# A change to a kernel

A Trainium2 kernel in raw Bass. Each change is traced through the code before it is run; then its result is given, and at the end why.

## The inputs

From the reference program:

~~~python
kernel_name = 'mk_gnn_resnorm_d2_gnn_r8_a1c2d4'
~~~

The reference program's inputs, by name, type and shape:

~~~text
x: float32 [6250, 128]
src: int32 [106250]
dst: int32 [106250]
edge_attr_128: float32 [106250, 128]
L0_gnn_W: float32 [256, 384]
L0_gnn_b: float32 [256]
L0_gnn_gamma: float32 [256]
L0_gnn_beta: float32 [256]
L1_gnn_W1: float32 [128, 64]
L1_gnn_b1: float32 [64]
L1_gnn_W2: float32 [64, 128]
L1_gnn_b2: float32 [128]
L1_gnn_gamma: float32 [128]
L1_gnn_beta: float32 [128]
~~~

## The kernel

This version passes the check below. Parts that the changes do not touch are left out, as marked.

~~~python
from contextlib import ExitStack
import concourse.bass as bass
from concourse import mybir
ALU = mybir.AluOpType
ACT = mybir.ActivationFunctionType
AX_X = mybir.AxisListType.X
F32 = mybir.dt.float32
BF16 = mybir.dt.bfloat16
I32 = mybir.dt.int32
I16 = mybir.dt.int16
F16 = mybir.dt.float16
PE_ENGINE = mybir.EngineType.PE
DVE_ENGINE = mybir.EngineType.DVE
SP_ENGINE = mybir.EngineType.SP
ACT_ENGINE = mybir.EngineType.Activation
P = 128
N_NODES, N_EDGES, H = 6250, 106250, 128
Z = 2 * H
BLOCKS = -(-N_NODES // P)
ROWS = BLOCKS * P
LAST = N_NODES - (BLOCKS - 1) * P
T_IN = N_EDGES // P
TAIL = N_EDGES - P * T_IN
T_ALL = T_IN + 1
G_IN = 10
N_GROUPS_IN = T_IN // G_IN
G = 8
SLOTS = -(-((N_EDGES + 2 * -(-BLOCKS // 2) * P) // P) // (2 * G)) * (2 * G)
N_GROUPS = SLOTS // G
HALF = SLOTS // 2
REC = H + 2
BN_EPS = 1e-5
LN_EPS = 1e-5
# ... lines 34 to 40 stand in the diff
    if not isinstance(value, int) or value > 0:
        eng.wait_ge(semaphore, value)
def settle(eng, turns):
    eng.sem_inc(turns, 1)
def groups(eng, front, back, n, slots, lag=1, head=None):
    def turn(g, s, use):
        if not isinstance(g, int) or g < n:
            front(g, s, use)
        if back is not None and not (isinstance(g, int) and g < lag):
            back(g - lag, (s - lag) % slots, use if s >= lag else use - 1)
    head = head or 2 * slots
    for g in range(head):
        turn(g, g % slots, g // slots + 1)
    with eng.Fori(head // slots, n // slots) as it:
        for s in range(slots):
            turn(slots * it + s, s, it + 1)
    if back is not None:
        for g in range(n, n + lag):
            turn(g, g % slots, g // slots + 1)
def build(nc, x, src, dst, edge, W, bias, gamma0, beta0, W1, b1, W2, b2, gamma1, beta1, out):
    ctx = ExitStack()
    with ctx:
        def sb(name, shape, dt):
            return ctx.enter_context(nc.sbuf_tensor(name, shape, dt))
        def sem(name):
            return ctx.enter_context(nc.semaphore(name))
        rec_rows = nc.dram_tensor("rec_d", ((SLOTS + BLOCKS) * P, REC), F32).ap()
# ... lines 68 to 75 stand in the diff
        ident = sb("ident", [P, P], F32)
        identb = sb("identb", [P, P], BF16)
        ones = sb("ones", [P, P], F32)
# ... lines 79 to 85 stand in the diff
        row0 = sb("row0", [P, P], F32)
        blk_row = sb("blk_row", [1, 3, P * 7], I32)
        srcloc = sb("srcloc", [P, SLOTS], F32)
        l1_loc = sb("l1_loc", [P, SLOTS], F32)
        l1_idx = sb("l1_idx", [P, SLOTS], I32)
        weT = sb("weT", [P, Z], F32)
        stat = sb("stat", [P, 16], F32)
        bn_s = stat[:, 0:2]
        bn_t = stat[:, 2:4]
        ARENA = 39560
        arena = sb("arena", [P, ARENA], F32)
        cursor = [0]
        def fresh(at=0):
            cursor[0] = at
        def tmp(shape, dt):
            n = 1
            for s in shape:
                n *= s
            words = n if dt in (F32, I32) else -(-n // 2)
            v = arena[:, cursor[0]:cursor[0] + words]
            cursor[0] += words
            assert cursor[0] <= ARENA, cursor[0]
            if dt != F32:
                v = v.bitcast(dt)
                if dt in (BF16, I16, F16):
                    v = v[:, 0:n]
            if len(shape) == 2:
                v = v.rearrange("p (a b) -> p a b", a=shape[0])
            elif len(shape) == 3:
                v = v.rearrange("p (a b c) -> p a b c", a=shape[0], b=shape[1])
            return v
# ... lines 117 to 121 left out
        BIG = float(2 ** 17)
        FILLED = 7
        IN_SLOTS = 3
        src_i = tmp([T_PAD], I32)
        dst_i = tmp([T_PAD], I32)
        loc1 = tmp([T_PAD], F32)
        row_i = tmp([T_PAD], I32)
        lane_f = tmp([T_PAD], F32)
        tile_f = tmp([T_PAD], F32)
        v_a = tmp([T_PAD], F32)
        v_b = tmp([T_PAD], F32)
        APARTS_AT = ARENA - BLOCKS * 3 * Z // 2
        aparts = arena[:, APARTS_AT:ARENA].bitcast(BF16).rearrange("p (b k z) -> p b k z", b=BLOCKS, k=3)
        early_at = cursor[0]
        w_sb = tmp([2, 3 * H], F32)
        wabT = tmp([2 * Z], F32)
        bias_bc = tmp([Z], F32)
        xT = tmp([2, P], F32)
        b_f = tmp([2, Z], F32)
        hi_s = tmp([T_PAD], F16)
        hi_d = tmp([T_PAD], F16)
        t_int = tile_f.bitcast(I32)
        PADS = SLOTS - T_ALL
        pad_rows = arena[:, ARENA - PADS * REC:ARENA]
        HB, HK = BLOCKS * G_IN, KEYS * G_IN
        hot_s = tmp([4, HB], BF16)
        hot_c = tmp([2, HK], BF16)
        hot_d = tmp([2, HK], BF16)
        not_first = tmp([HK], BF16)
        blkrep = tmp([HK], F16)
        tribig = tmp([P], BF16)
        onesb = tmp([P], BF16)
        minus = tmp([P], BF16)
# ... lines 155 to 161 stand in the diff
        blkf4, tile_id4, tile_i = tmp([7], F32), tmp([7], F32), tmp([7], I32)
        zeros = tmp([REC], F32)
        lane, lane_row, pad_dst, pad_row = tmp([1], I32), tmp([1], I32), tmp([1], I32), tmp([1], F32)
        pos10, pos_d = tmp([G_IN], F32), tmp([G_IN], F32)
        p_i, l_i, k_i = tmp([G_IN], I32), tmp([G_IN], I32), tmp([G_IN], I32)
        HOTS = 5
        list_at = cursor[0]
        hot_tile = tmp([HOTS, SLOTS], F16)
        tmp([3 * SLOTS - HOTS * SLOTS // 2], F32)
        chain = arena[:, list_at:list_at + 2 * HK].rearrange("p (a n) -> p a n", a=2)
        l_words = arena[:, list_at:list_at + 3 * SLOTS]
        assert list_at + 3 * SLOTS <= cursor[0]
        e_buf = tmp([IN_SLOTS, G_IN, REC], F32)
        e_idx = tmp([IN_SLOTS, G_IN], I32)
        t_buf = tmp([REC], F32)
        keep_at = cursor[0]
        PADS_FREE = BLOCKS - 2 - -(-PADS * REC * 2 // (3 * Z))
        fresh(early_at)
        off_lane = tmp([HOTS, P], F16)
        hot_lane = tmp([HOTS, 2, P], F16)
        fresh(keep_at)
        assert cursor[0] <= APARTS_AT, (cursor[0], APARTS_AT)
        s_const, s_ci, s_x, s_w = sem("const"), sem("const_int"), sem("x_loaded"), sem("w_loaded")
        s_sl0, s_dl0 = sem("src_loaded"), sem("dst_loaded")
        s_turn, s_sp_turn = sem("pool_turns"), sem("sync_turns")
# ... lines 187 to 218 left out
        def zero_last_tiles(eng, kind, blocks, there):
            for b0 in range(blocks.start, blocks.stop, 13):
                n = min(13, blocks.stop - b0)
                _, last = nc.values_load_multi_w_load_instructions(
                    last_tile[0:1, b0:b0 + n], engines=[kind], min_val=0, max_val=SLOTS - 1,
# ... lines 224 to 231 left out
        with nc.Block() as block:
            @block.sync
            def _(sp):
# ... lines 235 to 241 left out
                sp.dma_start(rec_d[:, T_ALL:SLOTS, :].rearrange("p t r -> p (t r)"), pad_rows).then_inc(s_tail0, 16)
# ... lines 243 to 253 left out
                sp.dma_start(x1_tab[0:ROWS, :].rearrange("(p b) f -> p (b f)", p=P), pad_rows[:, 0:BLOCKS * (H + 1)]).then_inc(s_blank, 16)
                sp.dma_start(x1_tab[PAD_ROW:PAD_ROW + P, :], pad_rows[:, 0:H + 1]).then_inc(s_blank, 16)
                with sp.Fori(1, N_GROUPS_IN // IN_SLOTS) as it:
                    for s in range(IN_SLOTS):
                        sp.wait_ge(s_es[s], it * (16 * G_IN))
                        settle(sp, s_sp_turn)
# ... lines 260 to 270 left out
            def _(pool):
# ... lines 272 to 276 left out
                nc.gpsimd.iota(blkrep, [[1, KEYS], [0, G_IN]], base=0, channel_multiplier=0,
# ... lines 278 to 287 left out
                nc.gpsimd.affine_select(out=tri[:], in_=ones[:], compare_op=ALU.is_gt, fill=0.0, base=0,
# ... lines 289 to 294 left out
                nc.gpsimd.iota(tile_id, [[1, 7]], base=0, channel_multiplier=7, allow_small_or_imprecise_dtypes=True).then_inc(s_const, 1)
# ... lines 296 to 298 left out
                def scatter(it1, s):
                    pool.wait_ge(s_el[s], it1 * 16)
                    pool.wait_ge(s_er[s], it1 * 3)
                    settle(pool, s_turn)
                    for k in range(G_IN):
                        nc.gpsimd.indirect_dma_start(rec_rows, bass.IndirectOffsetOnAxis(e_idx[:, s, k:k + 1], 0),
# ... lines 305 to 316 left out
                nc.gpsimd.indirect_dma_start(rec_rows, bass.IndirectOffsetOnAxis(row_i[0:TAIL, T_IN:T_ALL], 0),
# ... lines 318 to 322 left out
            def _(act):
# ... lines 324 to 347 left out
                def fill(g, s, used):
# ... lines 349 to 352 left out
                    nc.scalar.activation(e_buf[:, s, :, H:H + 1].bitcast(I32).rearrange("p g a -> p (g a)"), dst_i[:, cols], ACT.Copy).then_inc(s_er[s], 1)
# ... lines 354 to 371 left out
                nc.scalar.activation(t_buf[:, H:H + 1].bitcast(I32), dst_i[:, T_IN:T_ALL], ACT.Copy).then_inc(s_tr, 1)
# ... lines 373 to 413 left out
            def _(dve):
                n = [0]
                def after(ins):
                    n[0] += 1
                    ins.then_inc(s_kc, 1)
                    dve.wait_ge(s_kc, n[0])
                def hot(dest, hi, b):
                    n = dest.shape[1]
                    return nc.vector.tensor_tensor(by_col(dest), hi[:, bass.ds(b * G_IN, G_IN)].unsqueeze(1).broadcast_to([P, n // G_IN, G_IN]),
                                                   by_col(blkrep[:, 0:n]), ALU.is_equal)
                def chain_starts(places, counted, n):
                    upto, first = chain[:, 0, 0:n * G_IN], chain[:, 1, 0:n * G_IN]
                    after(nc.vector.tensor_tensor_scan(upto, not_first[:, 0:n * G_IN], counted, 0.0, ALU.mult, ALU.add))
                    after(nc.vector.tensor_tensor(first, upto, counted, ALU.subtract))
                    after(nc.vector.scalar_tensor_tensor(by_col(places), tstart[:, 0:n].unsqueeze(2).broadcast_to([P, n, G_IN]), float(P), by_col(first),
                                                         ALU.mult, ALU.add))
                def block_tiles(counted, n):
                    after(nc.vector.tensor_reduce(total[:, 0:n], by_col(counted), op=ALU.add, axis=AX_X))
                    after(nc.vector.tensor_scalar(tnum[:, 0:n], total[:, 0:n], 127.0, None, ALU.add))
                    after(nc.vector.tensor_scalar(tnum[:, 0:n], tnum[:, 0:n], 7, None, ALU.logical_shift_right))
                    after(nc.vector.tensor_scalar(tiles[:, 0:n], tnum[:, 0:n], 1.0, None, ALU.max))
                    after(nc.vector.tensor_tensor_scan(tend[:, 0:n], tiles[:, 0:n], tiles[:, 0:n], 0.0, ALU.add, ALU.bypass))
                    after(nc.vector.tensor_tensor(tstart[:, 0:n], tend[:, 0:n], tiles[:, 0:n], ALU.subtract))
                def blocks_of(ids, found, n):
                    for c in range(7):
                        last = nc.vector.tensor_scalar(tcmp[:, c, 0:n], tend[:, 0:n], ids[:, c:c + 1], None, ALU.is_le)
                    after(last)
                    after(nc.vector.tensor_reduce(found, tcmp[:, :, 0:n], op=ALU.add, axis=AX_X))
                    after(nc.vector.tensor_scalar(found, found, float(n - 1), None, ALU.min))
                def tile_blocks():
# ... lines 444 to 457 stand in the diff
                    after(nc.vector.tensor_copy(tile_id4, tile_i))
                    blocks_of(tile_id4, blkf4, BLOCKS)
                    nc.vector.tensor_tensor(blki[:, 2, :], blkf, blkf4, ALU.subtract).then_inc(s_blk, 1)
                def key(hi, ids):
                    after(nc.vector.tensor_scalar(t_int, ids, 7, None, ALU.logical_shift_right))
                    after(nc.vector.tensor_copy(hi, t_int))
                nc.vector.memset(pad_rows, 0.0).then_inc(s_pz, 1)
                dve.wait_ge(s_pz, 1)
                dve.wait_ge(s_lane0, 1)
                after(nc.vector.tensor_scalar(lane_row, lane, 15, None, ALU.bitwise_and))
                after(nc.vector.tensor_scalar(pad_dst, lane_row, float(N_NODES), None, ALU.add))
                nc.vector.tensor_copy(pad_rows.bitcast(I32).rearrange("p (t r) -> p t r", r=REC)[:, :, H], pad_dst.broadcast_to([P, PADS])).then_inc(s_pz, 1)
                dve.wait_ge(s_zero, 1)
                nc.vector.tensor_copy(zeros.bitcast(I32)[:, H:H + 1], pad_dst).then_inc(s_zero, 1)
                nc.vector.tensor_scalar(pad_row, lane, float(PAD_ROW), None, ALU.add)
                dve.wait_ge(s_sl0, 32)
                key(hi_s, src_i)
                dve.wait_ge(s_const, 9)
                for b in range(NB):
                    if b >= 4:
                        dve.wait_ge(s_cs, b - 3)
                    hot(hot_s[:, b % 4, :], hi_s, b).then_inc(s_hs, 1)
                    if b == 0:
                        after(nc.vector.scalar_tensor_tensor(tri[:], ident[:], BIG, tri[:], ALU.mult, ALU.add))
                        nc.vector.tensor_copy(tribig, tri[:]).then_inc(s_tri, 1)
# ... lines 483 to 488 left out
                after(nc.vector.tensor_scalar(total[:, 0:BLOCKS], tend[:, 0:BLOCKS], -1.0, 0.0, ALU.add, ALU.max))
# ... lines 490 to 496 left out
                after(nc.vector.tensor_scalar(v_a, src_i, float(EARLY_BLOCKS * P), float(PAIRS), ALU.is_ge, ALU.mult))
                after(nc.vector.tensor_tensor(hi_d, t_int, v_a, ALU.add))
                for b in range(NB):
# ... lines 500 to 510 left out
                    nc.vector.scalar_tensor_tensor(row_i[:, b * G_IN:(b + 1) * G_IN], l_i, float(SLOTS), k_i, ALU.mult, ALU.add).then_inc(s_row, 1)
                tile_blocks()
                windows()
                after(nc.vector.tensor_scalar(early_src, tend[:, EARLY_BLOCKS - 1:EARLY_BLOCKS], float(EARLY_TILES), None, ALU.is_le))
                dve.wait_ge(s_cd, NB)
                block_tiles(COUNT_D, KEYS)
                chain_starts(CHAIN_D, COUNT_D, KEYS)
# ... lines 518 to 526 left out
                dve.sem_inc(s_val, 1)
# ... lines 528 to 540 left out
                    nc.vector.tensor_scalar(k_i, p_i, 7, None, ALU.logical_shift_right).then_inc(s_card, 1)
                    dve.wait_ge(s_card, 4 * b + 3)
                    nc.vector.tensor_scalar(lane_f[:, cols], l_i, -1.0, -1.0, ALU.mult, ALU.add)
                    nc.vector.tensor_copy(tile_f[:, cols], k_i).then_inc(s_card, 1)
                def next_hot(b, s):
                    hot(hot_d[:, s, :], hi_d, b).then_inc(s_hd, 1)
                places(0)
                next_hot(1, 1)
                dve.wait_ge(s_card, 4)
                for k in range(G_IN):
                    hots(k, k % HOTS, k + 1 - HOTS if k >= HOTS else None)
                places(1)
                with dve.Fori(1, NB // 2) as it:
                    for h in range(2):
                        b = 2 * it + h
                        next_hot(b, h)
                        dve.wait_ge(s_card, 4 * b)
                        for k in range(G_IN):
                            hots((b - 1) * G_IN + k, k % HOTS, b * G_IN + (k + 1 - HOTS - G_IN))
                        places(b)
                dve.wait_ge(s_card, 4 * NB)
                for k in range(G_IN):
                    hots((NB - 1) * G_IN + k, k % HOTS, (NB - 1) * G_IN + k + 1 - HOTS)
                dve.wait_ge(s_list, T_PAD)
                both = psum[:, 4:8, 0:HALF]
                l_a, l_b, l_c = l_words[:, 0:SLOTS], l_words[:, SLOTS:2 * SLOTS].bitcast(I32), l_words[:, 2 * SLOTS:3 * SLOTS].bitcast(I32)
# ... lines 567 to 577 stand in the diff
            def _(pe):
                pe.wait_ge(s_w, 32)
                pe.wait_ge(s_const, 9)
                for h in range(2):
                    for part, dest in ((0, bank(4)[:, h * P:(h + 1) * P]), (1, bank(4)[:, Z + h * P:Z + (h + 1) * P]),
                                       (2, bank(5)[:, h * P:(h + 1) * P])):
                        last = nc.tensor.transpose(dest, w_sb[:, h, part * H:(part + 1) * H], ident[:])
                last.then_inc(s_wt, 1)
                def transpose(b):
                    if b >= 2:
                        pe.wait_ge(s_xe, b - 1)
                    nc.tensor.transpose(x_bank(b), x_sb[:, b, :], ident[:]).then_inc(s_xt, 1)
                def product(b):
                    if b + 1 < BLOCKS:
                        transpose(b + 1)
                    pe.wait_ge(s_xe, b + 1)
                    if b >= 2:
                        pe.wait_ge(s_p[2], b - 1)
                        pe.wait_ge(s_bc, b - 1)
                    nc.tensor.matmul(bank(4 + b % 2), xT[:, b % 2, :], wabT, start=True, stop=False, skip_group_check=True)
                    nc.tensor.matmul(bank(4 + b % 2)[:, 0:Z], row0[:], bias_bc, start=False, stop=True, skip_group_check=True).then_inc(s_ab, 1)
                def less(b, i):
                    if i == 0:
                        pe.wait_ge(s_bc, b + 1)
                    pe.wait_ge(s_p[i], b + 1)
                    nc.tensor.matmul(bank(4 + b % 2)[:, 0:Z], minus, aparts[:, b, i, :], start=False, stop=True, skip_group_check=True).then_inc(s_m[i], 1)
# ... lines 604 to 675 left out
        Y_GROUPS = SLOTS // YG
# ... lines 677 to 694 left out
        def piece(j):
            at = (j + 1) % CS * CG
            return slice(at, at + CG)
# ... lines 698 to 706 left out
        with nc.Block() as block:
            @block.sync
            def _(sp):
# ... lines 710 to 712 left out
                def load(g, s, use):
                    wait(sp, s_bg[s], (use - 1) * (16 * YG))
                    settle(sp, s_sp_turn)
                    for done in (s_sl, s_oh, s_et):
                        wait(sp, done, g - 3)
                        settle(sp, s_sp_turn)
# ... lines 719 to 726 left out
            def _(pool):
                def gather(g, s, use):
                    wait(pool, s_rl[s], use * 16)
                    wait(pool, s_za, 2 * g - 6)
                    settle(pool, s_turn)
                    for k in range(YG):
                        nc.gpsimd.indirect_dma_start(bg[:, s, k, :], None, b_tab,
                                                     bass.IndirectOffsetOnAxis(rec[:, s, k, H:H + 1].bitcast(I32), 0)).then_inc(s_bg[s], 16)
# ... lines 735 to 761 left out
                def after(ins):
                    n[0] += 1
                    ins.then_inc(s_fc, 1)
                    dve.wait_ge(s_fc, n[0])
# ... lines 766 to 805 left out
            def _(pe):
# ... lines 807 to 817 left out
                def product(g, s, use):
                    _, blocks = nc.values_load_multi_w_load_instructions(
                        blk_row[0:1, 0, bass.ds(g * YG, YG)], engines=[PE_ENGINE], min_val=0, max_val=BLOCKS - 1,
# ... lines 821 to 849 left out
        x_ring = tmp([2, G, H + 1], F32)
# ... lines 851 to 859 left out
        PAUSE = EARLY_TILES // (CG * YG) // CS + 1
        assert EARLY_TILES == (PAUSE * CS - 1) * CG * YG
# ... lines 862 to 872 left out
                    step(CS * PAUSE + j, j, PAUSE)
            with eng.Fori(PAUSE + (1 if after_steps else 0), CHUNKS // CS) as it:
                for j in range(CS):
                    step(CS * it + j, j, it)
        def chunk_half(j, h):
            return zl[:, piece(j), h, :]
        def ring(j, g):
            return (CG * j + g) % 4
        fresh(after_ring)
        x1 = tmp([BLOCKS, H + 1], F32)
        norms = []
        def norm_arrays():
            norms.append([tmp([BLOCKS], F32) for _ in range(6)] + [tmp([BLOCKS, 6], F32), tmp([BLOCKS, 2], F32)])
        norm_arrays()
        xb = tmp([2, G, H + 1], F32)
        gi = tmp([4, G], I32)
        agg1 = tmp([2 * PAIRS, H + 1], F32)
        enh = tmp([BLOCKS, H], F32)
        scr0 = enh
        x1b = tmp([BLOCKS, H], F32)
        hT = tmp([2, 512], F32)
        w1s = tmp([64], F32)
        b1s = tmp([1], F32)
        junk_a, junk_d = tmp([4, H], F32), tmp([4, H], F32)
        w2_mean = tmp([1], F32)
        fresh(BLOCKS * H)
# ... lines 899 to 905 stand in the diff
        BY_ACT = [range(16, 24), range(41, BLOCKS)]
        def span(blocks):
            return slice(blocks.start, blocks.stop)
        class Norm:
            def __init__(self, tag, parts):
                self.total, self.less_mean, self.squares, self.deviation, self.root, self.less_scaled, self.six, self.two = parts
                self.dve = sem(f"{tag}_dve_stats")
                self.act = sem(f"{tag}_act_deviation")
                self.inverted = sem(f"{tag}_inverse")
            def dve_stats(self, i, y):
                for b in BY_DVE[i]:
                    last = nc.vector.bn_stats(self.six[:, b, :], y[:, b, 0:H])
                last.then_inc(self.dve, 1)
                nc.vector.wait_ge(self.dve, 2 * i + 1)
                for b in BY_DVE[i]:
                    last = nc.vector.bn_aggr(self.two[:, b, :], self.six[:, b, :])
                last.then_inc(self.dve, 1)
            def dve_root(self, i):
                nc.vector.wait_ge(self.act, 5 * i + 5)
                nc.vector.reciprocal(self.root[:, PARTS[i]], self.deviation[:, PARTS[i]]).then_inc(self.inverted, 1)
                nc.vector.wait_ge(self.inverted, 2 * i + 1)
                a = span(BY_ACT[i])
                nc.vector.tensor_tensor(self.less_scaled[:, a], self.less_mean[:, a], self.root[:, a], ALU.mult).then_inc(self.inverted, 1)
            def act_stats(self, i, y, junk):
                a = span(BY_ACT[i])
                for b in BY_ACT[i]:
# ... lines 932 to 961 left out
        x1e = flat[:, 0:EARLY_BLOCKS * (H + 1)].rearrange("p (b f) -> p b f", f=H + 1)
        x_ring2 = flat[:, 0:2 * G * (H + 1)].rearrange("p (s k f) -> p s k f", s=2, k=G)
        XS = 4
        def ring_slot(s):
            return x_ring[:, s, :, :] if s < 2 else x_ring2[:, s - 2, :, :]
        def ring_half(i):
            return x_ring if i == 0 else x_ring2
        rest = flat[:, EARLY_BLOCKS * (H + 1):]
        six = rest[:, 0:EARLY_BLOCKS * 6].rearrange("p (b f) -> p b f", f=6)
        two = rest[:, EARLY_BLOCKS * 6:EARLY_BLOCKS * 8].rearrange("p (b f) -> p b f", f=2)
        ve, re, te = (rest[:, EARLY_BLOCKS * i:EARLY_BLOCKS * (i + 1)] for i in (8, 9, 10))
        s_ek, s_x1e = sem("early_chain"), sem("early_x1")
        s_xe = [sem(f"x1_gathered{i}") for i in range(XS)]
        s_be = [sem(f"early_stored{i}") for i in range(2)]
        EARLY_IN = [len(range(i, EARLY, XS)) * (16 * G) for i in range(XS)]
        s_wl = sem("w12_loaded")
        hotg = flat[:, BLOCKS * H - 4 * G * P:].rearrange("p (s k n) -> p s k n", s=2, k=G)
# ... lines 979 to 986 left out
        DIRECT = N_GROUPS - EARLY
        ROUNDS = EARLY // 2
        RING = 6
        assert 4 * HEAD >= 2 * len(CH) + 1 and EARLY % 2 == 0 and DIRECT >= 4 * ROUNDS and 6 * G % RING == 0
        def first_tile(kind, n):
            return n * G if kind == "early" else n * G + EARLY * G
        def turns(eng, step):
            def round_of(i):
                before = (6 * i - 1, 5, "direct", 4 * i - 1)
                order = (("early", 2 * i, 0, i + 1), ("direct", 4 * i, 0, i + 1), ("direct", 4 * i + 1, 1, i + 1),
                         ("early", 2 * i + 1, 1, i + 1), ("direct", 4 * i + 2, 2, i + 1), ("direct", 4 * i + 3, 3, i + 1))
                for place, (kind, n, s, use) in enumerate(order):
                    step(6 * i + place, place, kind, n, s, use, None if isinstance(i, int) and i == 0 and place == 0 else before)
                    before = (6 * i + place, place, kind, n)
            for i in range(HEAD):
                round_of(i)
            with eng.Fori(HEAD, ROUNDS) as it:
                round_of(it)
            before = (6 * ROUNDS - 1, 5, "direct", 4 * ROUNDS - 1)
            for j, n in enumerate(range(4 * ROUNDS, DIRECT)):
                step(6 * ROUNDS + j, j, "direct", n, n % XS, n // XS + 1, before)
                before = (6 * ROUNDS + j, j, "direct", n)
        with nc.Block() as block:
            @block.sync
            def _(sp):
                def load(c, j, it):
                    if isinstance(c, int) and c < AHEAD:
                        return
                    if isinstance(c, int) and c == AHEAD:
                        for s in range(YS):
                            sp.wait_ge(s_zs[s], (Y_GROUPS // YS) * 16)
                    wait(sp, s_mt, CG * c - CG * (CS - 1))
                    settle(sp, s_sp_turn)
# ... lines 1020 to 1031 stand in the diff
                sp.dma_start(w2s[64:65, :], b2.rearrange("(a n) -> a n", a=1)).then_inc(s_wl, 16)
                with nc.allow_non_contiguous_dma(reason="a column, once"):
                    sp.dma_start(b1s[0:64, :], b1.rearrange("(p a) -> p a", a=1)).then_inc(s_wl, 16)
                for i, v in enumerate((gamma1, beta1)):
                    sp.dma_start(gb[:, i, :], v.rearrange("(a n) -> a n", a=1).broadcast_to([P, H])).then_inc(s_wl, 16)
                for n in range(EARLY):
                    sp.wait_ge(s_be[n // 2 % 2], (n // 4 + 1) * 16)
                    if n >= 2:
                        sp.wait_ge(s_sg, 24 * n - 40)
                    sp.dma_start(xb[:, n % 2, :, :].rearrange("p k f -> p (k f)"), early_d[:, n, :]).then_inc(s_xb2[n % 2], 16)
                sp.wait_ge(s_wl, 16 * 6)
            @block.gpsimd
# ... lines 1044 to 1050 stand in the diff
                        pool.wait_ge(s_xe[g % XS], (g // XS + 1) * (16 * G))
# ... lines 1052 to 1061 stand in the diff
                keep(EARLY // 2 - 1)
                for i in range(2):
                    pool.wait_ge(s_be[i], len(range(i, EARLY // 2, 2)) * 16)
                def rows(s):
                    for k in range(G):
                        nc.gpsimd.indirect_dma_start(ring_slot(s)[:, k, :], None, x1_tab, bass.IndirectOffsetOnAxis(gi[:, s, k:k + 1], 0)).then_inc(s_xe[s], 16)
                pool.wait_ge(s_xs, 48)
                settle(pool, s_turn)
                def gather(n, s, use):
                    wait(pool, s_gi, n + 1)
                    if s < 2:
                        wait(pool, s_sg, 24 * (2 * use) + (8 * s - 80))
                    else:
                        wait(pool, s_sg, 24 * (2 * use) + (8 * s - 72))
                    settle(pool, s_turn)
                    rows(s)
                groups(pool, gather, None, 4 * ROUNDS, XS, head=XS)
                for n in range(4 * ROUNDS, DIRECT):
                    pool.wait_ge(s_gi, n + 1)
                    before = n - XS
                    pool.wait_ge(s_sg, 8 * (3 * (before // 2) + 2 + before % 2 if before < 4 * ROUNDS else 2 * ROUNDS + before + 1))
                    rows(n % XS)
            @block.scalar
            def _(act):
                def copies(c, j):
                    for g in range(CG):
# ... lines 1088 to 1125 left out
                for i in range(2):
                    norm0.act_scale(i, agg, x1, s_x1a)
                act.wait_ge(s_xs, 16)
                for c, (b0, nb) in enumerate(CH):
                    act.wait_ge(s_t1, c + 1)
                    nc.scalar.activation(x1T[:, b0:b0 + nb, :].rearrange("p b n -> p (b n)"), bank(c % 2)[:, 0:nb * P], ACT.Copy).then_inc(s_t1c, 1)
                def columns(n, s, use):
                    if not (isinstance(n, int) and n < XS):
                        act.wait_ge(s_xe[s], (use - 1) * (16 * G) + EARLY_IN[s])
                    nc.scalar.activation(gi[:, s, :], l1_idx[:, bass.ds(n * G + EARLY * G, G)], ACT.Copy).then_inc(s_gi, 1)
                    if not isinstance(n, int):
                        return
                    if n % 2 == 1 and n // 2 < len(CH):
                        relu(n // 2)
                    if n % 2 == 0 and 1 <= n // 2 <= len(CH):
                        enhanced(n // 2 - 1)
                def relu(c):
                    nb = CH[c][1]
                    act.wait_ge(s_m1, c + 1)
                    if c >= 2:
                        act.wait_ge(s_m2, c - 1)
                    nc.scalar.activation(hT[0:64, c % 2, 0:nb * P], bank(6)[0:64, 0:nb * P], ACT.Relu, bias=b1s[0:64, :]).then_inc(s_m1c, 1)
                def enhanced(c):
                    b0, nb = CH[c]
                    act.wait_ge(s_m2, c + 1)
                    for k in range(nb):
# ... lines 1152 to 1157 stand in the diff
                    _, firsts = nc.values_load_multi_w_load_instructions(
                        blk_row[0:1, 0, :].rearrange("a (g k) -> a g k", k=YG)[:, bass.ds(c * CG, CG), 0], engines=[DVE_ENGINE], min_val=0, max_val=BLOCKS - 1,
                        skip_runtime_bounds_check_because="the ids are clamped when made")
                    return firsts
                def add(c, j, g, first):
                    n, r = c * CG + g, ring(j, g)
                    wait(dve, s_sc, n + 1)
                    wait(dve, s_fl, n + 2)
                    dest = agg[:, bass.ds(first, YG), :].rearrange("p a f -> p (a f)")
                    nc.vector.tensor_tensor(dest, bank(4 + r), dest, ALU.add).then_inc(s_fl, 1)
                def hots(c, g):
                    wait(dve, s_sc, c * CG + (g - CG + 1))
                    for k in range(YG):
                        t = (c * CG + g) * YG + k
                        last = nc.vector.tensor_scalar(hotf[:, g, k, :], iota1, srcloc[:, bass.ds(t, 1)], None, ALU.is_equal)
                    last.then_inc(s_hf, 1)
                def step(c, j, it):
                    u, v = chunk_half(j, 0), chunk_half(j, 1)
                    dve.wait_ge(s_lg, c + 1)
                    dve.wait_ge(s_v, c + 1)
                    nc.vector.scalar_tensor_tensor(v, ex[:, j % 2, :, :], -1.0, v, ALU.mult, ALU.max).then_inc(s_spl, 1)
                    dve.wait_ge(s_sig, c + 1)
                    before = not (isinstance(c, int) and c == 0)
                    if before:
                        firsts = adds(c - 1)
                    dve.wait_ge(s_spl, c + 1)
                    for g in range(CG):
                        nc.vector.tensor_tensor(u[:, g, :], u[:, g, :], v[:, g, :], ALU.mult).then_inc(s_msgT, 1)
# ... lines 1186 to 1191 stand in the diff
                                        2.0, None, ALU.mult).then_inc(s_fl, 1)
                n_early = [0]
                def early(ins):
                    n_early[0] += 1
                    ins.then_inc(s_ek, 1)
                    dve.wait_ge(s_ek, n_early[0])
                def normalise_early():
                    dve.wait_ge(s_fl, EARLY_TILES // YG + 2)
                    for b in range(EARLY_BLOCKS):
                        last = nc.vector.bn_stats(six[:, b, :], agg[:, b, :])
                    early(last)
                    for b in range(EARLY_BLOCKS):
                        last = nc.vector.bn_aggr(two[:, b, :], six[:, b, :])
                    early(last)
                    early(nc.vector.tensor_scalar(ve, two[:, :, 1:2].rearrange("p b a -> p (b a)"), LN_EPS, None, ALU.add))
                    early(nc.vector.tensor_scalar(re.bitcast(I32), ve.bitcast(I32), 1, None, ALU.logical_shift_right))
                    early(nc.vector.tensor_scalar(re.bitcast(I32), re.bitcast(I32), -1.0, float(0x5f3759df), ALU.mult, ALU.add))
                    for _ in range(4):
                        early(nc.vector.tensor_tensor(te, re, re, ALU.mult))
                        early(nc.vector.tensor_tensor(te, te, ve, ALU.mult))
                        early(nc.vector.tensor_scalar(te, te, -0.5, 1.5, ALU.mult, ALU.add))
                        early(nc.vector.tensor_tensor(re, re, te, ALU.mult))
                    nc.vector.memset(x1e[:, :, H:H + 1], 1.0)
                    for b in range(EARLY_BLOCKS):
                        last = nc.vector.tensor_scalar(x1e[:, b, 0:H], agg[:, b, :], two[:, b, 0:1], re[:, b:b + 1], ALU.subtract, ALU.mult)
# ... lines 1217 to 1229 left out
                def pairs_of(kind, n):
                    _, pairs = nc.values_load_multi_w_load_instructions(
                        blk_row[0:1, 1, bass.ds(first_tile(kind, n), G)], engines=[DVE_ENGINE], min_val=0, max_val=PAIRS - 1,
# ... lines 1233 to 1239 left out
                def hots_and_adds(u, place, kind, n, s, use, before):
# ... lines 1241 to 1243 left out
                    for k in range(G):
                        t = first_tile(kind, n) + k
                        last = nc.vector.tensor_scalar(hotg[:, place % 2, k, :], iota256[:], l1_loc[:, bass.ds(t, 1)], None, ALU.is_equal)
                        if before is not None:
                            if k == G - 1:
# ... lines 1249 to 1263 left out
                dve.sem_inc(s_fg, 1)
# ... lines 1265 to 1273 left out
                pairs = pairs_of("direct", DIRECT - 1)
                for k in range(G):
                    pair_add(2 * ROUNDS + DIRECT - 1, DIRECT - 1 - 4 * ROUNDS, k, pairs[k])
            @block.tensor
            def _(pe):
# ... lines 1279 to 1285 left out
                def segment(c, j, g):
                    n, r = c * CG + g, ring(j, g)
                    _, window = nc.values_load_multi_w_load_instructions(
                        blk_row[0:1, 2, bass.ds(n * YG, YG)], engines=[PE_ENGINE], min_val=0, max_val=YG - 1,
# ... lines 1290 to 1336 left out
                def product(u, place, kind, n, s, use, before):
# ... lines 1338 to 1342 left out
                    else:
                        wait(pe, s_xe[s], use * (16 * G) + EARLY_IN[s])
                    rows = xb[:, s, :, :] if kind == "early" else ring_slot(s)
                    for k in range(G):
# ... lines 1347 to 1441 left out
def kernel(**inputs):
# ... lines 1443 to 1448 left out
    for name in _INS:
        a = _np.ascontiguousarray(inputs[name])
        arrays[f"in_{name}"] = a
        args.append(nc.dram_tensor(f"in_{name}", a.shape, _mybir.dt.from_np(a.dtype), kind="ExternalInput").ap())
    args.append(nc.dram_tensor("out_0", (N_NODES, H), _mybir.dt.float32, kind="ExternalOutput").ap())
# ... lines 1454 to 1456 left out
~~~

## The check

Each version is built for the chip and then run in the instruction-level simulator with its race detector on. The run must end, and the outputs must be finite and agree with the reference within bounds. A version can fail by a data race, a semaphore race, a deadlock, NaN or inf, wrong values, a read of memory that it has not written, or a refusal by the build. The simulator fills memory that was never written with NaN and refuses most reads of bytes that still belong to an earlier tile.

## Change 1, to the kernel above

~~~diff
--- before.py
+++ after.py
@@ -34,7 +34,9 @@
 ALPHA = 0.2
 INVALID = 127 * P
 TILE_RUN = 80
-EARLY, EARLY_BLOCKS, EARLY_TILES = 34, 16, 300
+EARLY, EARLY_BLOCKS, EARLY_TILES = 36, 16, 300
+LAST_FIRST = 2
+END_TILES = LAST_FIRST * G
 PAIRS = -(-BLOCKS // 2)
 KEYS = 2 * PAIRS
 def wait(eng, semaphore, value):
@@ -68,8 +70,8 @@
         rec_d = rec_rows[0:SLOTS * P].rearrange("(p t) r -> p t r", p=P)
         b_tab = nc.dram_tensor("b_tab", (ROWS, Z), F32).ap()
         z_d = nc.dram_tensor("z_d", (P, SLOTS // 4, 4 * Z), F32).ap()
-        PAD_ROW = ROWS + EARLY_BLOCKS * P
-        x1_tab = nc.dram_tensor("x1_tab", (PAD_ROW + P, H + 1), F32).ap()
+        PAD_ROW, EARLY_ROW = ROWS, ROWS + P
+        x1_tab = nc.dram_tensor("x1_tab", (EARLY_ROW + EARLY_BLOCKS * P, H + 1), F32).ap()
         early_d = nc.dram_tensor("early_d", (P, EARLY, G * (H + 1)), F32).ap()
         blk_d = nc.dram_tensor("blk_d", (3, P, 7), I32).ap()
         x_sb = sb("x_sb", [P, BLOCKS, H], F32)
@@ -79,7 +81,7 @@
         tri = sb("tri", [P, P], F32)
         iota256 = sb("iota256", [P, 2 * P], F32)
         iota1 = iota256[:, 0:P]
-        need = sb("need", [P, 1], I32)
+        need = sb("need", [P, 2], I32)
         iota1b = sb("iota1b", [P, P], BF16)
         iota1h = sb("iota1h", [P, P], F16)
         iota_t = sb("iota_t", [P, SLOTS // TILE_RUN, TILE_RUN + 2], F16)
@@ -155,7 +157,8 @@
         restb = tmp([P], BF16)
         total = tmp([KEYS], F32)
         tiles, tend, tstart = tmp([KEYS], F32), tmp([KEYS], F32), tmp([KEYS], F32)
-        early_src, early_key = tmp([1], F32), tmp([1], F32)
+        early_src, early_key, end_empty = tmp([1], F32), tmp([1], F32), tmp([1], F32)
+        tile_in_list = tmp([7], F32)
         tnum, last_tile = tmp([KEYS], I32), tmp([BLOCKS], I32)
         tcmp, blkf, tile_id = tmp([7, KEYS], F32), tmp([7], F32), tmp([7], F32)
         blki = tmp([3, 7], I32)
@@ -444,14 +447,19 @@
                     blocks_of(tile_id, blkf, BLOCKS)
                     nc.vector.tensor_copy(blki[:, 0, :], blkf).then_inc(s_blk, 1)
                 def tile_pairs():
-                    blocks_of(tile_id, blkf, KEYS)
+                    after(nc.vector.tensor_scalar(tile_in_list, tile_id, float(END_TILES), float(SLOTS), ALU.is_lt, ALU.mult))
+                    after(nc.vector.scalar_tensor_tensor(tile_in_list, tile_id, -float(END_TILES), tile_in_list, ALU.add, ALU.add))
+                    blocks_of(tile_in_list, blkf, KEYS)
                     after(nc.vector.tensor_scalar(blkf4, blkf, float(PAIRS), -float(PAIRS), ALU.is_ge, ALU.mult))
                     nc.vector.tensor_tensor(blki[:, 1, :], blkf, blkf4, ALU.add).then_inc(s_blk, 1)
                 def early_enough():
-                    after(nc.vector.tensor_scalar(early_key, tend[:, PAIRS - 1:PAIRS], float(G * EARLY), None, ALU.is_ge))
+                    after(nc.vector.tensor_scalar(end_empty, tend[:, KEYS - 1:KEYS], float(SLOTS - END_TILES), None, ALU.is_le))
+                    after(nc.vector.tensor_scalar(early_key, tend[:, PAIRS - 1:PAIRS], float(G * EARLY - END_TILES), None, ALU.is_ge))
                     after(nc.vector.tensor_tensor(early_src, early_src, early_key, ALU.mult))
-                    after(nc.vector.tensor_scalar(early_key, early_src, float(ROWS), None, ALU.mult))
-                    nc.vector.tensor_scalar(need[:], early_src, -32.0, 48.0, ALU.mult, ALU.add)
+                    after(nc.vector.tensor_tensor(early_src, early_src, end_empty, ALU.mult))
+                    after(nc.vector.tensor_scalar(early_key, early_src, float(EARLY_ROW), None, ALU.mult))
+                    nc.vector.tensor_scalar(need[:, 0:1], early_src, -32.0, 48.0, ALU.mult, ALU.add)
+                    nc.vector.tensor_scalar(need[:, 1:2], end_empty, -1.0, 2.0, ALU.mult, ALU.add)
                 def windows():
                     after(nc.vector.tensor_copy(tile_i, tile_id))
                     after(nc.vector.tensor_scalar(tile_i, tile_i, 2, 2, ALU.logical_shift_right, ALU.logical_shift_left))
@@ -567,11 +575,15 @@
                 after(nc.vector.tensor_copy(l_a.rearrange("p (a n) -> p a n", a=2), both[:, 0:2, :]))
                 after(nc.vector.tensor_copy(l_b.rearrange("p (a n) -> p a n", a=2), both[:, 2:4, :]))
                 after(nc.vector.tensor_scalar(l_c, l_b, 511, None, ALU.bitwise_and))
-                after(nc.vector.tensor_copy(l1_loc[:], l_c))
+                turned = ((slice(END_TILES, SLOTS), slice(0, SLOTS - END_TILES)), (slice(0, END_TILES), slice(SLOTS - END_TILES, SLOTS)))
+                for to, frm in turned:
+                    after(nc.vector.tensor_copy(l1_loc[:, to], l_c[:, frm]))
                 after(nc.vector.tensor_scalar(l_c, l_b, 9, None, ALU.logical_shift_right))
-                after(nc.vector.scalar_tensor_tensor(l1_idx[:], l_a, 4.0, l_c, ALU.mult, ALU.add))
-                after(nc.vector.tensor_scalar(l1_idx[:, 0:G * EARLY], l1_idx[:, 0:G * EARLY], early_key, None, ALU.add))
+                for to, frm in turned:
+                    after(nc.vector.scalar_tensor_tensor(l1_idx[:, to], l_a[:, frm], 4.0, l_c[:, frm], ALU.mult, ALU.add))
                 padded = l_words[:, 0:SLOTS]
+                after(nc.vector.tensor_scalar(padded[:, END_TILES:G * EARLY], l1_loc[:, END_TILES:G * EARLY], 0.0, early_key, ALU.is_gt, ALU.mult))
+                after(nc.vector.tensor_tensor(l1_idx[:, END_TILES:G * EARLY], l1_idx[:, END_TILES:G * EARLY], padded[:, END_TILES:G * EARLY], ALU.add))
                 after(nc.vector.tensor_scalar(padded, l1_loc[:], 0.0, pad_row, ALU.is_equal, ALU.mult))
                 after(nc.vector.tensor_tensor(l1_idx[:], l1_idx[:], padded, ALU.max))
             @block.tensor
@@ -899,7 +911,7 @@
         gb = tmp([2, H], F32)
         w2s = tmp([H], F32)
         assert cursor[0] <= (BLOCKS + 3) * H
-        s_xs = sem("x1_stored")
+        s_xs, s_end = sem("x1_stored"), sem("rows_of_end_final")
         eps = stat[:, 14:15]
         PARTS = [slice(0, 24), slice(24, BLOCKS)]
         BY_DVE = [range(0, 16), range(24, 41)]
@@ -1020,12 +1032,14 @@
                     sp.dma_start(zl[:, piece(j), :, :].rearrange("p g h n -> p g (h n)"), z_d[:, bass.ds(c * CG, CG), :]).then_inc(s_zl[j], 16)
                 def store_early():
                     sp.wait_ge(s_x1e, 1)
-                    sp.dma_start(x1_tab[ROWS:ROWS + EARLY_BLOCKS * P, :].rearrange("(b p) f -> p b f", p=P), x1e).then_inc(s_xs, 16)
+                    sp.dma_start(x1_tab[EARLY_ROW:EARLY_ROW + EARLY_BLOCKS * P, :].rearrange("(b p) f -> p b f", p=P), x1e).then_inc(s_xs, 16)
                 chunks(sp, load, store_early, CS - 1)
                 for i, part in enumerate(PARTS):
                     sp.wait_ge(s_x1w, i + 1)
                     sp.wait_ge(s_x1a, i + 1)
                     sp.dma_start(x1_tab[0:ROWS, :].rearrange("(b p) f -> p b f", p=P)[:, part, :], x1[:, part, :]).then_inc(s_xs, 16)
+                sp.wait_ge(s_xs, 48)
+                sp.sem_inc(s_end, 1)
                 sp.wait_ge(s_fl, CHUNKS * CG + 2)
                 sp.dma_start(w1s, W1).then_inc(s_wl, 16)
                 sp.dma_start(w2s[0:64, :], W2).then_inc(s_wl, 16)
@@ -1044,7 +1058,8 @@
             def _(pool):
                 nc.gpsimd.memset(eps, LN_EPS).then_inc(s_eps, 1)
                 ready = nc.gpsimd.value_load(need[0:1, 0:1], min_val=16, max_val=48)
-                pool.wait_ge(s_xs, ready)
+                end_ready = nc.gpsimd.value_load(need[0:1, 1:2], min_val=1, max_val=2)
+                pool.wait_ge(s_end, end_ready)
                 settle(pool, s_turn)
                 def keep(q):
                     for g in (2 * q, 2 * q + 1):
@@ -1052,10 +1067,13 @@
                     pool.dma_start(early_d[:, 2 * q:2 * q + 2, :].rearrange("p g c -> p (g c)"),
                                    ring_half(q % 2).rearrange("p s k f -> p (s k f)")).then_inc(s_be[q % 2], 16)
                 for g in range(EARLY):
+                    if g == LAST_FIRST:
+                        pool.wait_ge(s_xs, ready)
+                        settle(pool, s_turn)
                     if g >= XS and g % 2 == 0:
                         pool.wait_ge(s_be[g // 2 % 2], g // XS * 16)
                     for k in range(G):
-                        nc.gpsimd.indirect_dma_start(ring_slot(g % XS)[:, k, :], None, x1_tab,
+                        nc.gpsimd.indirect_dma_start(ring_slot(g % XS)[:, k, :], None, x1_tab[0:EARLY_ROW, :] if g < LAST_FIRST else x1_tab,
                                                      bass.IndirectOffsetOnAxis(l1_idx[:, g * G + k:g * G + k + 1], 0)).then_inc(s_xe[g % XS], 16)
                     if g >= 2 and g % 2 == 0:
                         keep(g // 2 - 1)
@@ -1152,6 +1170,8 @@
                         last = nc.scalar.activation(junk_a[:, k, :], bank(7)[:, k * P:(k + 1) * P], ACT.Square, accum_out=enh_squares[:, b0 + k:b0 + k + 1])
                     last.then_inc(s_m2c, 1)
                 groups(act, columns, None, DIRECT, XS, head=4 * HEAD)
+                for n in range(DIRECT // XS * XS, DIRECT):
+                    columns(n, n % XS, n // XS + 1)
             @block.vector
             def _(dve):
                 def adds(c):
@@ -1186,6 +1206,7 @@
                         if before:
                             add(c - 1, (j - 1) % CS, g, firsts[g])
                         hots(c, g)
+                dve.sem_inc(s_end, 1)
                 nc.vector.memset(zerob, 0.0).then_inc(s_zw, 1)
                 nc.vector.memset(agg[:, BLOCKS:BLOCKS + 3, :].rearrange("p b f -> p (b f)"), 0.0).then_inc(s_fl, 1)
                 nc.vector.tensor_scalar(agg[:, 0:BLOCKS, :].rearrange("p b f -> p (b f)"), x_sb[:].rearrange("p b f -> p (b f)"),
~~~

### Trace

1. Hunks in order.
 - Constants: EARLY 34→36, new LAST_FIRST=2 and END_TILES=16.
 - DRAM `x1_tab`: PAD_ROW moves to ROWS, early rows to EARLY_ROW=ROWS+P.
 - `need` becomes [P,2].
 - Arena gains `end_empty` [1] and `tile_in_list` [7].
 - `tile_pairs`, `early_enough`: rotated tile ids, new flag.
 - Lists: `l1_loc`, `l1_idx` written rotated; early offset masked.
 - Semaphore `s_end`, incremented by SP and DVE, waited on by Pool.
 - SP: early store at EARLY_ROW, wait `s_xs` 48, increment.
 - Pool: two groups gathered before the `s_xs` wait, from `x1_tab[0:EARLY_ROW, :]`.
 - ACT: a tail loop over `columns`.
 - DVE: `dve.sem_inc(s_end, 1)`.

2. Sizes. 112650//128 = 880, so SLOTS=880, N_GROUPS=110, BLOCKS=49, PAIRS=25, KEYS=50. DIRECT goes 76→74 and ROUNDS 17→18. The assertion needs EARLY even and 74 >= 72: both hold. `first_tile("direct", 73)` = 584+288 = 872, ending at 880, exactly SLOTS.

3. Does the rotation agree in lists and pair ids? Lists: new tiles 16..879 take old 0..863, and new 0..15 take old 864..879. Ids: tile 0 gives 880, then 0-16+880 = 864; tile 15 gives 879; tile 16 gives 0; tile 879 gives 863. They match. Ids 880..895 map to 864..879 and no group reads them. `after` orders each write before its read, and `ids[:, c:c + 1]` is still an F32 [P,1] scalar.

4. Is the early-row condition still right? Early groups from `LAST_FIRST` on cover tiles 16..287, which are list tiles 0..271. `tend[PAIRS-1] >= 288-16` = 272 guarantees early sources there. Tiles 0..15 never get the EARLY_ROW offset. Closed.

5. Padding. Formerly PAD_ROW exceeded every early row, so `max` chose it. Now PAD_ROW is lower, so an empty place with the offset would win the `max` wrongly. The new `l1_loc > 0` times `early_key` leaves an empty place without offset, and `max` then raises it to PAD_ROW+lane. For a real place the later `padded` is 0 and `max` changes nothing. `padded` aliases `l_a`, whose last reader is the rotated `scalar_tensor_tensor`, waited through `after`. The F32/I32 mix in the add is the same dtype handling as the `max`: VectorE computes in fp32 and these rows are far below 2^24. Closed by the mask line.

6. Arena: growth is 8 words; T_PAD is not printed. With 840 (the least multiple of 10 holding 831 columns with an even block count) the allocations add up to about 20199 words below APARTS_AT = 39560-18816 = 20744, leaving about 2 KiB. In bytes, 80796+ against 82976; the 32 new bytes are already in the sum. It fits, with T_PAD as the stated assumption.

7. `need`. Column 0 is 48 or 16; column 1 is 2 - end_empty, so 1 or 2, within the `value_load` bounds. Both writes read flags already waited on, occupy disjoint columns, and are read in a later block.

8. `s_end` meaning. `dve.sem_inc(s_end, 1)` stands at the level of the body of DVE's function, after the definition of `step`, so it runs first in that block. SP's increment follows `sp.wait_ge(s_xs, 48)`. With end_empty=1 Pool starts at once; with 0 it needs both. Can either increment meet a wait for 1? SP's increment needs `s_x1w` and `s_x1a`, fed by norm work that DVE issues after its increment and by results built on it. DVE's increment therefore always precedes SP's, and the value 1 has one source. For 2, both are required. The register wait is followed by `settle`, as with the others. No semaphore race.

9. What do groups 0 and 1 read early? end_empty means the last list tile in use is at or before 864, so tiles 0..15 hold only empty places and indices PAD_ROW+lane, ROWS..ROWS+127. Who wrote those rows? Block one: `x1_tab[PAD_ROW:PAD_ROW + P, :]` from zeroed `pad_rows`, plus rows 0:ROWS blanked. So all of `x1_tab[0:EARLY_ROW]` is written, and the unwritten early rows are outside the view. Bounds: ROWS+127 < EARLY_ROW.

10. Does that gather race with SP's later writes? SP writes 0:ROWS and EARLY_ROW upward; the rows gathered lie between. A comparison by whole views would set the gather against the writes to 0:ROWS, but the kernel before already gathers from the whole table after `s_xs` 16 when the early path applies, with 0:ROWS still to be stored. If end_empty is 0, the `s_xs` 48 wait orders it all. Closed for the rows actually touched.

11. Where do they write? Slots 0 and 1 are `x_ring`, a separate `tmp`; slots 2 and 3 are `x_ring2` in `flat`, which overlaps `x1e`. Groups 2 and 3 come only after `pool.wait_ge(s_xs, ready)`, once `x1e` has been stored. Might `x_ring` overlap something live in the first chunks? Lines around its allocation are left out; the printed `tmp` gives it its own words and `fresh(after_ring)` names the point past it. No printed alias appears.

12. Early loop with 36. g=4 waits `s_be[0]` 16, supplied by `keep(0)` at g=2. At g=34 `keep(16)` runs; the last is `keep(17)`, groups 34 and 35, slots 2 and 3, `ring_half(1)`: right. The final waits are 9*16 on each `s_be`, matching nine stores each. SP's n=35 waits `s_be[1]` for (8+1)*16 = 144. EARLY_IN is 9*128 for all four slots.

13. Direct tail. `groups` with `back=None` runs ACT to 74//4*4 = 72, so 72 and 73 would be lost; the new loop issues exactly those. `columns(72, 0, 19)` waits `s_xe[0]` for (18+9)*128, which is nine early groups plus direct 0,4..68 (18 of them): reachable. n//2 = 36 exceeds len(CH), at most 49 and by the HEAD assertion bounded by (4*HEAD-1)/2; with four blocks to a 512-wide `hT` chunk it is about 13, so no extra `relu` or `enhanced`.

14. Pool tail: n=72, before=68: 8*(3*34+2) = 832. Direct 68 has place 6*17+1 = 103, finishing at 104*8 = 832. n=73 gives 840, place 104. PE waits (19+9)*128 on slot 0, supplied by gather 72. The last `pair_add` index is 36+73 = 109 = 6*18+1, place 1: agrees with `turns`.

15. Deadlock by SP's new wait? SP stops at `s_xs` 48 before loading W1, W2. The x1 stores depend on norms, not on those weights nor on Pool's early groups; Pool's `s_eps` memset precedes its waits. SP then serves `s_be` copies. No cycle in printed lines.

16. Weighing: the riskiest access is the immediate gather into `x_ring` from padding rows. It closes on the block-one zero store and the narrowed `x1_tab[0:EARLY_ROW, :]`. What remains is the unprinted surroundings of `x_ring` and the detector's treatment of gathers. A pass is forecast.

Verdict before the run: it passes the check (chance of passing: 82 in 100).

### Result

The version passed the check. It also gave the right result on a Trainium2 chip.

## Why change 1 passed

A near version deadlocked:

~~~text
DeadlockException: Deadlock detected!
simulate(): machine quiescent with 5 timeline(s) still parked — deadlock:
  The program has branches, so an instruction said to be still to come may never run.
  Core 0: PL is stuck at I-10798 (EventSemaphore, just before kernel.py:1085): list_columns (Sem225) is 72 and must be >= 73. Everything found on this core that adds to it has run; ACT I-11429 (Activation, kernel.py:1153) is the last in program order.
[cut]
~~~

From that version to this one:

~~~diff
--- before.py
+++ after.py
@@ -1171,4 +1171,6 @@
                     last.then_inc(s_m2c, 1)
                 groups(act, columns, None, DIRECT, XS, head=4 * HEAD)
+                for n in range(DIRECT // XS * XS, DIRECT):
+                    columns(n, n % XS, n // XS + 1)
             @block.vector
             def _(dve):
~~~

The place most easily broken is the end of the direct groups. `DIRECT = N_GROUPS - EARLY` is now 110 - 36 = 74, which is not a multiple of `XS = 4`.

ACT fills `gi` through `groups(act, columns, None, DIRECT, XS, head=4 * HEAD)`. Inside, the loop `eng.Fori(head // slots, n // slots)` ends at 74 // 4 = 18, so the last column filled is 71. No loop there issues a remainder of `front`: `for g in range(n, n + lag)` calls only `back`, and runs only under `if back is not None`, while here `back` is None. Pool's own tail, `for n in range(4 * ROUNDS, DIRECT)`, still asks for 72 and 73 with `pool.wait_ge(s_gi, n + 1)`.

The near version lacks only ACT's tail loop. Its message says `list_columns` "is 72 and must be >= 73", with every increment found having run. That semaphore is `s_gi`: counted from the line numbers of the diff, kernel.py:1153 is the `gi` activation with `.then_inc(s_gi, 1)`, and 72 and 73 are its increments and Pool's first tail wait.

The line that keeps it right is `for n in range(DIRECT // XS * XS, DIRECT):`, which calls `columns(72, 0, 19)` and `columns(73, 1, 19)`. Each first waits on `s_xe[s]` for (18 + 9) * 128 = 3456, which nine early and eighteen direct gathers of that slot supply.

The rule comes from the code and the message: a semaphore wait needs increments that add up to its count.

The trace in hindsight. The forecast was right. Step 13 decided it: it found that `groups` stops at 72 and that the new loop issues exactly the two missing columns; step 14 checked Pool and PE against them. The closing step nevertheless named the early gather into `x_ring` as the riskiest place, which the near run does not bear on. Step 9 is loose by one at "the last list tile in use is at or before 864": `tend` is an exclusive end, so the last tile in use is at most 863, and its finding stands. Its "zeroed `pad_rows`" is incomplete, because the code also copies `pad_dst` into column `H` of each record; that the rows are written does not depend on this. Step 13's "about 13" for `len(CH)` is a guess; the assertion on `HEAD` bounds it, but the value of `HEAD` is not printed. Step 6 assumed `T_PAD`, and step 11 rested on the left-out surroundings of `x_ring`; the run reported no fault in either.

To carry over. When a change alters a loop count that a helper divides by its slot count, check on every engine that the remainder iterations are still issued, and match each tail wait to an increment.
